# A change to a kernel

A Trainium2 kernel in raw Bass. Each change is traced through the code before it is run; then its result is given, and at the end why.

## The kernel

This version passes the check below. Parts that the changes do not touch are left out, as marked.

~~~python
from contextlib import ExitStack
import concourse.bass as bass
from concourse import mybir
ALU = mybir.AluOpType
ACT = mybir.ActivationFunctionType
F32 = mybir.dt.float32
BF16 = mybir.dt.bfloat16
F16 = mybir.dt.float16
I32 = mybir.dt.int32
P = 128
D = 128
H = 4
C = D // H
HC = C + 1
GATW = H * HC
BIG = 1.5e38
NEG_SLOPE, GAT_EPS = 0.2, 1e-16
LN_EPS, BN_EPS, STD_EPS, PNA_DELTA = 1e-5, 1e-5, 1e-30, 2.5
GAT, PNA = "gat", "pna"
KINDS = [GAT, GAT, GAT, PNA]
SLOTS = 4
BT = 5
GAT_SMALL = 19
ROWS_SLOTS = 2
G, W = 512, 16
GJ = G // P
HOTS = 4
CONVS = 4
STATES = 6
DENSE_T = 32
# ... lines 31 to 56 left out
    def gathered(self, rnd):
        return self.gathers0 + self.by_dma * 16 + rnd * (self.by_dma * 16)
    def updated(self, rnd, s):
        n = self.group_updates
        return rnd * (SLOTS * n) + (self.steps0 + (s + 1) * n)
def build(nc, x, src, dst, W0, b0, Ws, Wd, att_s, att_d, gat_b, M_w, M_b, U_w, U_b, gamma, beta,
          W1n, W1r, b1, W2n, W2r, b2, out):
    N, E = x.shape[0], src.shape[0]
    NT = 25
    NN = P * NT
    NB = NT // BT
    TAIL = N - (NT - 1) * P
    MID = N // 2
    LANE = 784
    EP = P * LANE
    LAST_LANE = E - (P - 1) * LANE
    assert 0 < TAIL <= P and 0 < LAST_LANE <= LANE and LANE % (14 * SLOTS) == 0
    nT = NN // W
    nC = EP // G
    CP = nC // 2
    nS = nC + nT - 1
    STEPS = -(-nS // STATES) * STATES
    QW = NT * W
    DUMP = nT + 4
    LAST_PAIR = E - (CP - 1) * 2 * G
    assert nC == 2 * CP and (nC - 1) * G < E and 0 < LAST_PAIR <= 2 * G and STEPS < 4 * P
    blocks = [(a, min(DENSE_T, nT - a)) for a in range(0, nT, DENSE_T)]
    NBK = len(blocks)
    TPB = DENSE_T * W // P
    def tiles(b):
        return range(TPB * b, min(TPB * b + TPB, NT))
    passes = []
    for n, kind in enumerate(KINDS):
        passes.append(Pass(n, kind, LANE, passes[-1] if passes else None))
    GMAX = max(SLOTS * p.steps * p.step_w for p in passes)
    RMAX = max(ROWS_SLOTS * p.steps * p.state_w for p in passes)
    TW = max(p.table_w for p in passes)
    with ExitStack() as ctx:
        def sb(name, shape, dt=F32):
            return ctx.enter_context(nc.sbuf_tensor(name, shape, dt))
        def ps(name, shape):
            return ctx.enter_context(nc.psum_tensor(name, shape, F32))
        def sem(name):
            return ctx.enter_context(nc.semaphore(name))
        table_d = {w: nc.dram_tensor(f"table{w}", (NN, w), F32).ap() for w in {p.table_w for p in passes}}
        rows_d = {w: nc.dram_tensor(f"rows{w}", (EP, w), F32).ap() for w in {p.state_w for p in passes}}
        start_ad_d = nc.dram_tensor("start_ad", (EP + NN, H), F32).ap()
        pe_src_d = nc.dram_tensor("pe_src_d", (LANE // 14 * P,), F16).ap()
        edge_d = nc.dram_tensor("edge_d", (nC, 3 * G), F16).ap()
        A_d = nc.dram_tensor("A_d", (DUMP + STEPS, P, QW), F32).ap()
        SIDE = GMAX + RMAX
        SIDE_W = max(LANE * H, NT * (GATW + H))
        TAB = SIDE + SIDE_W
        TAB_W = NT * 3 * TW // 2
        ROOT = TAB + TAB_W
        ABUF = DENSE_T * QW
        U = 2 * ABUF
        MB = U + NT * D
        BIGW = max(ROOT + NT * D, MB + 2 * DENSE_T * W)
        big = sb("big", [P, BIGW])
        xt = sb("xt", [P, NT, D])
        hT = sb("hT", [P, NT, P])
        pick = sb("pick", [P, NN])
        src_i = sb("src_i", [P, LANE], I32)
        dst_i = sb("dst_i", [P, LANE], I32)
        keep_all = sb("keep", [P, 2, LANE + 1])
        keep = keep_all[:, :, 0:LANE]
        fresh = sb("fresh", [P, LANE], BF16)
        src_win = sb("src_win", [P, SLOTS, 14], I32)
        keep_win = sb("keep_win", [P, SLOTS, 2, 14])
# ... lines 127 to 129 left out
        before = sb("before", [P, P])
# ... lines 131 to 134 left out
        same = sb("same", [P, 2, P])
# ... lines 136 to 158 left out
        eps = sb("eps", [P, 2])
        span8 = sb("span8", [P, LANE], BF16)
        e_b = sb("e_b", [P, 15, H])
        top_b = sb("top_b", [P, 14, H])
# ... lines 163 to 170 left out
        Z = sb("Z", [P, 4 * D])
# ... lines 172 to 183 left out
        ring = big[:, 0:SIDE]
        side = big[:, SIDE:SIDE + SIDE_W]
        table_s = big[:, TAB:TAB + TAB_W].bitcast(BF16).rearrange("p (t c w) -> p t c w", c=3, w=TW)
        root = big[:, ROOT:ROOT + NT * D].rearrange("p (t d) -> p t d", d=D)
        u = big[:, U:U + NT * D].rearrange("p (t d) -> p t d", d=D)
        assert TAB + TAB_W <= MB and ROOT >= U
        abuf = [big[:, z * ABUF:(z + 1) * ABUF].rearrange("p (b q) -> p b q", q=QW) for z in range(2)]
        mb = [big[:, MB + z * DENSE_T * W:MB + (z + 1) * DENSE_T * W] for z in range(2)]
        h1 = pick[:].rearrange("p (t d) -> p t d", d=D)
        def words(at, n):
            return big[:, at:at + n]
        src_g = words(0, 2 * G).bitcast(I32)
        dst_g = words(2 * G, 2 * G).bitcast(I32)
        part_i = [words((2 + k) * 2 * G, 2 * G).bitcast(I32) for k in range(4)]
        dlow = words(12 * G, 2 * G)
        edge_s = words(14 * G, 3 * G).bitcast(F16).rearrange("p (a f e) -> p a f e", a=2, f=3)
        edge_t = words(17 * G, 6 * G).bitcast(F16).rearrange("p (k f e) -> p k f e", k=4, f=3)
        q_t = words(23 * G, 2 * G).bitcast(F16).rearrange("p (k e) -> p k e", k=4)
# ... lines 202 to 212 left out
        T_c = words(32 * G + QW // 2 + P // 2 + 16, 4)
        assert 33 * G <= SIDE
        hot_q = words(0, HOTS * GJ * QW // 2).bitcast(BF16).rearrange("p (z j q) -> p z j q", z=HOTS, j=GJ)
        hot_l = words(8 * G, HOTS * GJ * P // 2).bitcast(BF16).rearrange("p (z j q) -> p z j q", z=HOTS, j=GJ)
        state_a = words(10 * G, STATES * QW).rearrange("p (z q) -> p z q", z=STATES)
        assert HOTS * GJ * QW // 2 <= 8 * G and 10 * G + STATES * QW <= 17 * G
        qT = words(TAB, 4 * G).rearrange("p (j t) -> p j t", j=GJ)
        loT = words(TAB + 4 * G, 2 * G).bitcast(BF16).rearrange("p (j t) -> p j t", j=GJ)
        assert TAB + 8 * G <= U
        dist = words(MB, 2 * QW).bitcast(BF16).rearrange("p (z q) -> p z q", z=4)
        w_raw = pick[:, 0:16 * D].rearrange("p (k d) -> p k d", d=D)
# ... lines 224 to 226 left out
        PS = LANE // 14
# ... lines 228 to 232 left out
        def gathered_rows(p, s):
            n = p.steps * p.step_w
            return ring[:, s * n:(s + 1) * n].rearrange("p (k w) -> p k w", w=p.step_w)
        def state_rows(p, r):
            n = p.steps * p.state_w
            return ring[:, GMAX + r * n:GMAX + (r + 1) * n].rearrange("p (k w) -> p k w", w=p.state_w)
        def ytab(p):
            return ring[:, 0:NT * p.table_w].rearrange("p (t w) -> p t w", w=p.table_w)
        aggT = ring[:, NT * 4 * D:NT * 4 * D + 8 * P].rearrange("p (a w) -> p a w", a=2)
        mean_sq = ring[:, NT * 4 * D + 8 * P:NT * 4 * D + 8 * P + BT * D].rearrange("p (t d) -> p t d", d=D)
        rest = ring[:, NT * (TW + D):NT * (2 * TW + D)].rearrange("p (t w) -> p t w", w=TW)
        assert NT * (2 * TW + D) <= GMAX and NT * 4 * D + 8 * P + BT * D <= SIDE and NT * 4 * D <= ABUF
        spans = [keep_all[:, 1, 1:LANE + 1], dst_i[:].bitcast(BF16)[:, 0:LANE],
                 dst_i[:].bitcast(BF16)[:, LANE:2 * LANE], span8[:]]
        def ends(p):
            return ring[:, 0:NT * p.state_w].rearrange("p (t w) -> p t w", w=p.state_w)
        def pick_t(t):
            return pick[:, P * t:P * t + P]
        ad_lane = side[:, 0:LANE * H].rearrange("p (j h) -> p j h", h=H)
        crossed = side[:, 0:NT * (GATW + H)].rearrange("p (t w) -> p t w", w=GATW + H)
        hbn = side[:, 0:NT * D].rearrange("p (t w) -> p t w", w=D)
        cleared, edges_cleared = sem("cleared"), sem("edges_cleared")
        src_in, dst_in, x_in = sem("src_in"), sem("dst_in"), sem("x_in")
        src_g_in, dst_g_in = sem("src_g_in"), sem("dst_g_in")
        w_in = sem("w_in")
        zero_in = sem("zero_in")
        const_rdy = sem("const_rdy")
        const_step = sem("const_step")
        wT_ps, wT_rdy = sem("wT_ps"), sem("wT_rdy")
        dl_ps = sem("dl_ps")
        dve_chain = sem("dve_chain")
        dl_rdy = sem("dl_rdy")
        lanes_rdy = sem("lanes_rdy")
        part_rdy, field_rdy, edge_rdy, edge_out = sem("part_rdy"), sem("field_rdy"), sem("edge_rdy"), sem("edge_out")
        marks_rdy, mark_ps, chunk_rdy, chunk_ps = sem("marks_rdy"), sem("mark_ps"), sem("chunk_rdy"), sem("chunk_ps")
        blk_rdy, c_rdy, edge_t_in = sem("blk_rdy"), sem("c_rdy"), sem("edge_t_in")
# ... lines 269 to 319 left out
        biased, stored = sem("biased"), sem("stored")
        loads = [(w_raw[:, 0, :], W0), (w_raw[:, 1, :], M_w[:, 0:D]), (w_raw[:, 2, :], M_w[:, D:2 * D]),
                 (w_raw[:, 3:16, :], U_w.rearrange("o (k d) -> o k d", d=D)),
                 (w_att[:, :, 0:D], Ws.rearrange("l k n -> k l n")),
# ... lines 324 to 328 left out
                 (rowb[:, BG:BG + 3, :], gat_b.partition_broadcast(P))]
        loads += [(rowb[:, n, :], v.partition_broadcast(P))
                  for n, v in ((B0, b0), (BM, M_b), (BU, U_b), (BGAM, gamma), (BBET, beta), (B1, b1), (B2, b2))]
        def dense_weights(m):
            if m == 0:
                return wT[:, 0, :], wT[:, 0, :]
            return w_sage[:, m - 1, 0:D], w_sage[:, m - 1, D:2 * D]
        block = ctx.enter_context(nc.Block())
        @block.sync
        def _(sp):
            def by_tiles(dram, t0, t1):
                return dram[t0 * P:t1 * P, :].rearrange("(t p) w -> p t w", p=P)
            edge_pairs = 2 * G
            sp.wait_ge(edges_cleared, 1)
            sp.dma_start(dst_g[0:CP - 1, :], dst[0:(CP - 1) * edge_pairs].rearrange("(p j) -> p j", j=edge_pairs)).then_inc(dst_g_in, 16)
            sp.dma_start(dst_g[CP - 1:CP, 0:LAST_PAIR],
                         dst[(CP - 1) * edge_pairs:E].rearrange("(a j) -> a j", a=1)).then_inc(dst_g_in, 16)
            sp.wait_ge(edges_cleared, 2)
            sp.dma_start(src_g[0:CP - 1, :], src[0:(CP - 1) * edge_pairs].rearrange("(p j) -> p j", j=edge_pairs)).then_inc(src_g_in, 16)
            sp.dma_start(src_g[CP - 1:CP, 0:LAST_PAIR],
                         src[(CP - 1) * edge_pairs:E].rearrange("(a j) -> a j", a=1)).then_inc(src_g_in, 16)
            sp.wait_ge(cleared, 1)
            sp.dma_start(xt[:, 0:NT - 1, :], by_tiles(x, 0, NT - 1)).then_inc(x_in, 16)
            sp.dma_start(xt[0:TAIL, NT - 1, :], x[(NT - 1) * P:N, :]).then_inc(x_in, 16)
            for to, frm in loads:
                sp.dma_start(to, frm).then_inc(w_in, 16)
            sp.wait_ge(cleared, 2)
            sp.dma_start(src_i[0:P - 1, :], src[0:(P - 1) * LANE].rearrange("(p j) -> p j", j=LANE)).then_inc(src_in, 16)
            sp.dma_start(src_i[P - 1:P, 0:LAST_LANE],
                         src[(P - 1) * LANE:E].rearrange("(a j) -> a j", a=1)).then_inc(src_in, 16)
            sp.wait_ge(cleared, 3)
            sp.dma_start(dst_i[0:P - 1, :], dst[0:(P - 1) * LANE].rearrange("(p j) -> p j", j=LANE)).then_inc(dst_in, 16)
            sp.dma_start(dst_i[P - 1:P, 0:LAST_LANE],
                         dst[(P - 1) * LANE:E].rearrange("(a j) -> a j", a=1)).then_inc(dst_in, 16)
            sp.wait_ge(edges_cleared, 3)
            sp.dma_start(start_ad_d[0:EP, :].rearrange("(p j) h -> p (j h)", p=P),
                         side[:, 0:LANE * H]).then_inc(zero_in, 16)
            sp.wait_ge(edge_rdy, 3)
            sp.dma_start(edge_d.rearrange("(p a) w -> p a w", a=2),
                         edge_s[0:CP, :, :, :].rearrange("p a f e -> p a (f e)")).then_inc(edge_out, 16)
            sp.wait_ge(blk_rdy, 1)
            with sp.Fori(0, STEPS // STATES, 1) as rnd:
                for z in range(STATES):
                    sp.wait_ge(state_rdy, rnd * STATES + (z + 1))
                    to = sp.value_load(blk[0:1, bass.ds(rnd * STATES + z, 1)], min_val=0, max_val=DUMP + STEPS - 1)
                    sp.dma_start(A_d[bass.ds(to, 1), :, :].rearrange("b p q -> p (b q)"),
                                 state_a[:, z, :]).then_inc(state_out[z], 16)
            for z in range(STATES):
                sp.wait_ge(state_out[z], 16 * (STEPS // STATES))
            def load_counts(m, b):
                a, n = blocks[b]
                at = NBK * m + b
                z = (at + 1) % 2
                if at >= 2:
                    sp.wait_ge(dense_ps, at - 1)
                if m == 0 and b >= 2:
                    sp.wait_ge(red_rdy, b - 1)
                sp.dma_start(abuf[z][:, 0:n, :], A_d[a:a + n, :, :].rearrange("b p q -> p b q")).then_inc(a_in[z], 16)
            sp.wait_ge(zero_in, 16)
            for b in range(NBK):
                load_counts(0, b)
# ... lines 390 to 392 left out
            for p in passes:
                for b in range(NB):
                    sp.wait_ge(y_rdy, 2 * NT * p.number + 2 * BT * (b + 1))
                    sp.dma_start(by_tiles(table_d[p.table_w], BT * b, BT * (b + 1)),
                                 ytab(p)[:, BT * b:BT * (b + 1), :]).then_inc(table_out, 16)
                if p.kind == GAT:
                    sp.wait_ge(ad_scattered, 16 * NT * (p.number + 1))
                    sp.dma_start(ad_lane, start_ad_d[0:EP, :].rearrange("(p j) h -> p j h", p=P)).then_inc(ad_in, 16)
                lanes = rows_d[p.state_w].rearrange("(p j) w -> p j w", j=LANE)
                def broadcast(rnd, s):
                    sp.dma_start(src_bc[:, s % 2, :], pe_src_d[bass.ds(
                        rnd * (SLOTS * P) + s * P, P)].partition_broadcast(P)).then_inc(src_bc_in[s % 2], 16)
                if p.by_pe and p.number:
                    sp.wait_ge(is_src_rdy, p.hots0)
                if p.by_pe:
                    broadcast(0, 0)
                    broadcast(0, 1)
                def store(rnd, final=False):
                    for s in range(SLOTS):
                        if p.by_pe and not (final and s >= SLOTS - 2):
                            sp.wait_ge(is_src_rdy, rnd * (p.hots * SLOTS) + (p.hots0 + p.hots * (s + 1)))
                            broadcast(rnd, s + 2)
                        sp.wait_ge(updated, p.updated(rnd, s))
                        sp.dma_start(lanes[:, bass.ds(rnd * (SLOTS * p.steps) + s * p.steps, p.steps), :],
                                     state_rows(p, s % ROWS_SLOTS)).then_inc(rows_out[s % ROWS_SLOTS], 16)
# ... lines 418 to 427 left out
            for b in range(NBK):
                sp.wait_ge(node_out, 2 * NT + tiles(b)[-1] + 1)
                if b < NBK - 1:
                    sp.dma_start(by_tiles(out, TPB * b, TPB * b + TPB), xt[:, TPB * b:TPB * b + TPB, :]).then_inc(stored, 16)
                else:
                    sp.dma_start(out[(NT - 1) * P:N, :], xt[0:TAIL, NT - 1, :]).then_inc(stored, 16)
            sp.wait_ge(stored, 16 * NBK)
            sp.wait_ge(zero_in, 16)
            sp.wait_ge(table_out, 16 * NB * len(passes))
            for r in range(ROWS_SLOTS):
                sp.wait_ge(rows_out[r], passes[-1].rows0 + passes[-1].groups // ROWS_SLOTS * 16)
        @block.gpsimd
        def _(pool):
            pool.memset(dst_g, NN).then_inc(edges_cleared, 1)
            pool.memset(src_g, 0).then_inc(edges_cleared, 1)
            pool.memset(side, 0.0).then_inc(edges_cleared, 1)
            pool.memset(ident[:], 0.0).then_inc(const_step, 1)
            pool.memset(before[:], 0.0).then_inc(const_step, 1)
            pool.wait_ge(const_step, 2)
            pool.affine_select(out=ident[:], in_=ident[:], compare_op=ALU.not_equal, fill=1.0, base=0,
                               pattern=[[-1, P]], channel_multiplier=1).then_inc(const_rdy, 1)
            pool.affine_select(out=before[:], in_=before[:], compare_op=ALU.is_ge, fill=1.0, base=0,
                               pattern=[[-1, P]], channel_multiplier=1).then_inc(const_rdy, 1)
            pool.iota(iota_t, [[1, G]], base=0, channel_multiplier=0,
                      allow_small_or_imprecise_dtypes=True).then_inc(const_rdy, 1)
            pool.iota(chunk_id[:], [[1, 2]], base=0, channel_multiplier=2,
                      allow_small_or_imprecise_dtypes=True).then_inc(const_rdy, 1)
            pool.iota(step_id[:], [[P, 4]], base=0, channel_multiplier=1,
                      allow_small_or_imprecise_dtypes=True).then_inc(const_rdy, 1)
            pool.iota(lane_last[:], [[LANE, 2]], base=LANE, channel_multiplier=LANE,
                      allow_small_or_imprecise_dtypes=True).then_inc(const_rdy, 1)
            pool.iota(node_id[:], [[P, NT]], base=0, channel_multiplier=1,
# ... lines 460 to 464 left out
            pool.wait_ge(c_rdy, 1)
            pool.wait_ge(edge_out, 16)
            for k in range(4):
                pool.indirect_dma_start(out=edge_t[:, k, :, :].rearrange("p f e -> p (f e)"), out_offset=None, in_=edge_d,
                                        in_offset=bass.IndirectOffsetOnAxis(ap=c_i[:, k:k + 1], axis=0)
                                        ).then_inc(edge_t_in, 16)
            for p in passes:
                g = p.number
                if p.kind == GAT:
                    if g:
                        pool.wait_ge(ad_in, 16 * g)
                    else:
                        pool.wait_ge(zero_in, 16)
                        pool.wait_ge(index_rdy, 2)
                    for t in range(NT):
# ... lines 480 to 518 left out
        def _(act):
            def deviations(n):
                for b in range(NB):
                    at = slice(BT * b, BT * (b + 1))
                    act.wait_ge(var_rdy, NB * n + b + 1)
                    nc.scalar.activation(rstd[:, at], mv[:, at, 1], ACT.Sqrt, bias=eps[:, 0:1]).then_inc(std_rdy, 1)
            def normalize(n):
                for b in range(NB):
                    act.wait_ge(norm_rdy, NB * n + b + 1)
                    for t in range(BT * b, BT * (b + 1)):
                        ins = nc.scalar.activation(u[:, t, :], xt[:, t, :], ACT.Relu, bias=shift[:, t:t + 1],
                                                   scale=rstd[:, t:t + 1])
                    ins.then_inc(u_rdy, 1)
            def keep_hT(stage):
                for b in range(7):
                    k = min(4, NT - 4 * b)
                    act.wait_ge(hT_ps, 7 * stage + b + 1)
                    nc.scalar.activation(hT[:, 4 * b:4 * b + k, :],
                                         psT[b % 2][:, 0:k * P].rearrange("f (t n) -> f t n", n=P),
                                         ACT.Relu).then_inc(hT_rdy, 1)
            def sums_out(m, b):
                at = NBK * m + b
                n = blocks[b][1] * W
                act.wait_ge(dense_ps, at + 1)
                if at >= 2:
                    act.wait_ge(node_out_ps, NT * ((at - 2) // NBK) + tiles((at - 2) % NBK)[-1] + 1)
                nc.scalar.copy(mb[at % 2][:, 0:n], psT[at % 2][:, 0:n]).then_inc(mb_rdy, 1)
            act.wait_ge(part_rdy, 1)
            nc.scalar.copy(edge_s[:, :, 0, :], part_i[0].rearrange("p (a e) -> p a e", a=2)).then_inc(edge_rdy, 1)
            act.wait_ge(part_rdy, 2)
            nc.scalar.copy(edge_s[:, :, 2, :], part_i[3].rearrange("p (a e) -> p a e", a=2)).then_inc(edge_rdy, 1)
            deviations(0)
            normalize(0)
            for k in range(4):
                act.wait_ge(loT_ps, k + 1)
                nc.scalar.copy(loT[:, :, k * P:(k + 1) * P],
                               psT[1][:].rearrange("p (j t) -> p j t", j=GJ)).then_inc(loT_rdy, 1)
            act.wait_ge(qT_rdy, 4)
            for t in range(STEPS + 1):
                if t < STEPS:
# ... lines 559 to 577 left out
            for p in passes:
# ... lines 579 to 588 left out
                def window(rnd, s):
                    at = bass.ds(rnd * (SLOTS * p.steps) + s * p.steps, p.steps)
                    z = s % SLOTS
                    nc.scalar.copy(src_win[:, z, 0:p.steps], src_i[:, at]).then_inc(src_rdy, 1)
                    nc.scalar.copy(keep_win[:, z, :, 0:p.steps], keep[:, :, at]).then_inc(keep_rdy, 1)
                def fetch(rnd, s, final=False):
                    if not p.by_pe or final and s == SLOTS:
                        return
                    act.wait_ge(fetched, rnd * SLOTS + (p.pe_groups0 + s + 1))
                    z = s % SLOTS
                    if type(rnd) is not int or rnd > 0 or s >= SLOTS:
                        act.wait_ge(updated, p.updated(rnd - 1, s))
                    rows = gathered_rows(p, z)
                    for k in range(p.by_pe):
                        ins = nc.scalar.copy(rows[:, p.by_dma + k, p.gather_at:p.gather_at + p.table_w],
                                             psY[k][:, 0:p.table_w])
                    ins.then_inc(fetched_rdy, 1)
# ... lines 606 to 619 left out
                def group(rnd, s, final):
                    if not (final and s >= SLOTS - 2):
                        if type(rnd) is not int or rnd > 0 or s >= 2:
                            act.wait_ge(gathered[(s - 2) % SLOTS], p.gathered(rnd if s >= 2 else rnd - 1))
                            act.wait_ge(updated, p.updated(rnd, s - 2))
                        window(rnd, s + 2)
                    if p.kind == GAT:
                        act.wait_ge(small, rnd * (GAT_SMALL * SLOTS) + (p.small0 + GAT_SMALL * s + 16))
                        nc.scalar.activation(cw_b[:], d_b[:], ACT.Exp).then_inc(exp_rdy, 1)
                        fetch(rnd, s + 1, final)
                        if not (final and s >= SLOTS - 2):
                            one_hots(rnd, s + 2)
                    else:
                        rows = gathered_rows(p, s)
                        act.wait_ge(gathered[s], p.gathered(rnd))
                        nc.scalar.activation(rows[:, :, 0:D], rows[:, :, D:2 * D], ACT.Square).then_inc(sq_rdy, 1)
                        nc.scalar.mul(rows[:, :, 2 * D:3 * D], rows[:, :, D:2 * D], -1.0).then_inc(sq_rdy, 1)
                if p.number:
                    act.wait_ge(updated, p.steps0 - 1)
                else:
                    act.wait_ge(src_in, 32)
                    act.wait_ge(lanes_rdy, 2)
                window(0, 0)
                window(0, 1)
                if p.by_pe:
                    act.wait_ge(split_rdy, p.splits0 + 5)
                    act.wait_ge(table_out, 16 * NB * (p.number + 1))
                    one_hots(0, 0)
                    act.wait_ge(ad_scattered, 16 * NT * (g + 1))
                    fetch(0, 0)
                    one_hots(0, 1)
                for s in range(SLOTS):
                    group(0, s, False)
# ... lines 653 to 699 left out
        def _(pe):
            def to_features(stage):
                for b in range(7):
                    if b >= 2:
                        pe.wait_ge(hT_rdy, 7 * stage + b - 1)
                    pe.wait_ge(u_rdy, NB * stage + min(4 * b + 3, NT - 1) // BT + 1)
                    for t in range(4 * b, min(4 * b + 4, NT)):
                        ins = nc.tensor.transpose(psT[b % 2][:, (t % 4) * P:(t % 4 + 1) * P], u[:, t, :], ident[:])
                    ins.then_inc(hT_ps, 1)
            def neighbour_sums(m, b, rows):
                at = NBK * m + b
                n = blocks[b][1]
                pe.wait_ge(a_in[(at + 1) % 2], 16 * (at // 2 + 1))
                if at >= 2:
                    pe.wait_ge(mb_rdy, at - 1)
                for s in range(NT):
                    ins = nc.tensor.matmul(psT[at % 2][:, 0:n * W].rearrange("f (b w) -> f b w", w=W), rows[:, s, :],
                                           abuf[(at + 1) % 2][:, 0:n, W * s:W * s + W], start=(s == 0), stop=(s == NT - 1))
                ins.then_inc(dense_ps, 1)
            def node_outputs(m, b):
                at = NBK * m + b
                neigh, own = dense_weights(m)
                pe.wait_ge(mb_rdy, at + 1)
                for t in tiles(b):
                    i = NT * m + t
                    if i >= 2:
                        pe.wait_ge(node_out, i - 1)
                    k = t - TPB * b
                    nc.tensor.matmul(psY[i % 2][:, 0:D], mb[at % 2][:, k * P:(k + 1) * P], neigh, start=True, stop=True)
                    nc.tensor.matmul(psY[i % 2][:, D:2 * D], hT[:, t, :], own, start=True, stop=True).then_inc(node_out_ps, 1)
            pe.wait_ge(const_rdy, 9)
            pe.wait_ge(marks_rdy, 1)
            for a in range(2):
                ins = nc.tensor.matmul(psH[:], ones[0:CP, :], marks[0:CP, a, :], start=(a == 0), stop=(a == 1))
            ins.then_inc(mark_ps, 1)
            pe.wait_ge(chunk_rdy, 1)
            for k in range(4):
                ins = nc.tensor.matmul(psS[:, k:k + 1], chunk1[:, k * P:(k + 1) * P], ident[:, 0:1], start=True, stop=True)
            ins.then_inc(chunk_ps, 1)
            pe.wait_ge(w_in, 16 * len(loads))
            for b in range(4):
                if b >= 2:
# ... lines 742 to 802 left out
            for p in passes:
# ... lines 804 to 811 left out
                def fetch(rnd):
                    for s in range(SLOTS):
                        for k in range(p.by_pe):
# ... lines 815 to 817 left out
                            for t in range(NT):
# ... lines 819 to 821 left out
                                for c in range(3):
                                    ins = nc.tensor.matmul(psY[k][:, 0:p.table_w], is_src[:, t, k * P:(k + 1) * P],
                                                           table_s[:, t, c, 0:p.table_w],
                                                           start=(t == 0 and c == 0), stop=(t == NT - 1 and c == 2))
                        ins.then_inc(fetched, 1)
                pe.wait_ge(y_rdy, 2 * NT * (p.number + 1))
# ... lines 828 to 843 left out
                for k in range(parts):
                    frm = lane_x[:, k, :] if p.kind == GAT else state_rows(p, 1)[:, p.steps - 1, k * D:(k + 1) * D]
                    ins = nc.tensor.transpose(psL[:, k * P:(k + 1) * P], frm, ident[:])
                ins.then_inc(laneT_ps, 1)
                pe.wait_ge(laneS_rdy, p.number + 1)
# ... lines 849 to 857 left out
                if p.kind == PNA:
                    pe.wait_ge(node_rdy, NT * (p.number + 1))
                    def node_sum(t):
                        n = P if t < NT - 1 else TAIL
                        pe.wait_ge(pna_rdy, t + 1)
                        return nc.tensor.matmul(psS[:, 0:D], ones[0:n, :], hbn[0:n, t, :], start=(t == 0), stop=(t == NT - 1))
                    for t in range(NT + 1):
# ... lines 865 to 873 left out
                        if t >= 1:
# ... lines 875 to 877 left out
                            pe.wait_ge(aggT_rdy, v + 1)
                            for k, c in enumerate((3, 0, 1, 2)):
                                ins = nc.tensor.matmul(psY[v % 2][:, 0:3 * D].rearrange("n (f d) -> n f d", d=D),
                                                       aggT[:, v % 2, k * P:(k + 1) * P], wT[:, 4 + c:16:4, :],
# ... lines 882 to 887 left out
                    for t in range(NT):
                        n = P if t < NT - 1 else TAIL
                        pe.wait_ge(bn_sq_in, t // BT + 1)
                        ins = nc.tensor.matmul(psS[:, D:2 * D], ones[0:n, :], root[0:n, t, :], start=(t == 0), stop=(t == NT - 1))
# ... lines 892 to 894 left out
            def back_to_features(b):
                bank = [psL, psZ][b % 2]
                if b >= 2:
                    pe.wait_ge(h1T_rdy, b - 1)
                pe.wait_ge(h1_rdy, tiles(b)[-1] + 1)
                for t in tiles(b):
                    k = t - TPB * b
                    ins = nc.tensor.transpose(bank[:, k * P:(k + 1) * P], h1[:, t, :], ident[:])
                ins.then_inc(h1T_ps, 1)
# ... lines 904 to 917 left out
        def _(dve):
            v = nc.vector
            chain = [0]
            def link(ins):
                chain[0] += 1
                ins.then_inc(dve_chain, 1)
                dve.wait_ge(dve_chain, chain[0])
            def over_heads(a, n):
                return a.unsqueeze(len(a.shape)).broadcast_to(list(a.shape) + [n])
            def over_feats(a):
                return a.unsqueeze(2).broadcast_to([P, a.shape[1], D])
            def over_tiles(a, n):
                return a.unsqueeze(1).broadcast_to([P, n, D])
            def moments(b):
                for t in range(BT * b, BT * (b + 1)):
                    ins = v.bn_stats(stats[:, t, :], xt[:, t, :])
                link(ins)
                for t in range(BT * b, BT * (b + 1)):
                    ins = v.bn_aggr(mv[:, t, :], stats[:, t, :])
                ins.then_inc(var_rdy, 1)
            def scales(norm):
                for b in range(NB):
                    at = slice(BT * b, BT * (b + 1))
                    dve.wait_ge(std_rdy, NB * norm + b + 1)
                    link(v.reciprocal(rstd[:, at], rstd[:, at]))
                    v.scalar_tensor_tensor(shift[:, at], mv[:, at, 0], -1.0, rstd[:, at],
                                           ALU.mult, ALU.mult).then_inc(norm_rdy, 1)
            v.memset(xt[:], 0.0).then_inc(cleared, 1)
            v.memset(src_i[:], 0).then_inc(cleared, 1)
            v.memset(dst_i[:], N).then_inc(cleared, 1)
            v.memset(eps[:, 0:1], LN_EPS)
            v.memset(eps[:, 1:2], STD_EPS)
            v.memset(carry[:], 0.0)
            link(v.memset(ones[:], 1.0))
            def fields():
                dve.wait_ge(dst_g_in, 32)
                v.tensor_single_scalar(part_i[0], dst_g, 4, op=ALU.arith_shift_right).then_inc(part_rdy, 1)
                v.tensor_single_scalar(part_i[1], dst_g, W - 1, op=ALU.bitwise_and).then_inc(field_rdy, 1)
                dve.wait_ge(src_g_in, 32)
                v.tensor_single_scalar(part_i[3], src_g, P - 1, op=ALU.bitwise_and).then_inc(part_rdy, 1)
                v.tensor_single_scalar(part_i[2], src_g, 7, op=ALU.arith_shift_right).then_inc(field_rdy, 1)
                dve.wait_ge(field_rdy, 1)
                v.tensor_scalar(dlow, part_i[1], 1.0, None, ALU.add).then_inc(field_rdy, 1)
                dve.wait_ge(field_rdy, 3)
                v.scalar_tensor_tensor(edge_s[:, :, 1, :], part_i[2].rearrange("p (a e) -> p a e", a=2), float(W),
                                       dlow.rearrange("p (a e) -> p a e", a=2), ALU.mult, ALU.add).then_inc(edge_rdy, 1)
            def path():
                dve.wait_ge(part_rdy, 1)
                dve.wait_ge(const_rdy, 9)
                link(v.tensor_copy(pos[:, 0:2], part_i[0].rearrange("p (a e) -> p a e", a=2)[:, :, 0]))
                link(v.tensor_scalar(pos[:, 2:4], chunk_id[:], 1.0, None, ALU.min))
                link(v.tensor_tensor(pos[:, 0:2], pos[:, 0:2], pos[:, 2:4], ALU.mult))
                link(v.tensor_tensor(pos[:, 0:2], pos[:, 0:2], chunk_id[:], ALU.add))
                for a in range(2):
                    ins = v.tensor_scalar(marks[:, a, :], iota_t, pos[:, a:a + 1], None, ALU.is_equal)
                ins.then_inc(marks_rdy, 1)
                v.tensor_copy(ident_h[:], ident[:])
                dve.wait_ge(mark_ps, 1)
                link(v.tensor_copy(mark, psH[:]))
                v.tensor_tensor_scan(chunk1, ones[:, 0:1].broadcast_to([P, G]), mark, 0.0, ALU.mult, ALU.add).then_inc(chunk_rdy, 1)
                dve.wait_ge(chunk_rdy, 1)
                link(v.scalar_tensor_tensor(blk_t[:, 0:STEPS], chunk1[:, 0:STEPS], float(DUMP - 1), mark[:, 1:STEPS + 1],
                                            ALU.add, ALU.mult))
                link(v.tensor_tensor(blk_t[:, 0:STEPS], blk_t[:, 0:STEPS], iota_t[:, 0:STEPS], ALU.add))
                link(v.scalar_tensor_tensor(blk_t[:, 0:STEPS], blk_t[:, 0:STEPS], 1.0, chunk1[:, 0:STEPS],
                                            ALU.add, ALU.subtract))
                dve.wait_ge(chunk_ps, 1)
                link(v.tensor_scalar(c_f, psS[:, 0:4], -1.0, None, ALU.add))
                v.tensor_copy(c_i, c_f).then_inc(c_rdy, 1)
                v.tensor_copy(blk[:, 0:STEPS], blk_t[:, 0:STEPS]).then_inc(blk_rdy, 1)
                link(v.tensor_tensor(T_c, step_id[:], c_f, ALU.subtract))
            def columns():
                dve.wait_ge(edge_t_in, 64)
                for k in range(4):
                    v.scalar_tensor_tensor(q_t[:, k, :], edge_t[:, k, 0, :], T_c[:, k:k + 1], edge_t[:, k, 1, :],
                                           ALU.is_equal, ALU.mult).then_inc(q_rdy, 1)
                for k in range(4):
                    dve.wait_ge(qT_ps, k + 1)
                    v.tensor_copy(qT[:, :, k * P:(k + 1) * P],
                                  psT[0][:].rearrange("p (j t) -> p j t", j=GJ)).then_inc(qT_rdy, 1)
            def counts():
                link(v.memset(state_a[:, STATES - 1, :], 0.0))
                def hots(t):
                    if t >= HOTS:
                        dve.wait_ge(conv_ps, t - HOTS + 1)
                    v.tensor_tensor(hot_l[:, t % HOTS, :, :], iota_l.unsqueeze(1).broadcast_to([P, GJ, P]),
                                    loT[:, :, t:t + 1].broadcast_to([P, GJ, P]), ALU.is_equal)
                    for j in range(GJ - 1):
                        ins = v.tensor_scalar(hot_q[:, t % HOTS, j, :], iota_q, qT[:, j, t:t + 1], None, ALU.is_equal)
                    ins.then_inc(hot_v, 1)
# ... lines 1008 to 1021 left out
            def weights():
                for b in range(4):
                    dve.wait_ge(wT_ps, b + 1)
                    v.tensor_copy(wT[:, 4 * b:4 * b + 4, :],
                                  psT[b % 2][:].rearrange("p (k d) -> p k d", d=D)).then_inc(wT_rdy, 1)
                dve.wait_ge(w_in, 16 * len(loads))
                link(v.tensor_tensor(att_sb[:, 0, :, :], att_sb[:, 0, :, :], w_att[:, :, 0:D], ALU.mult))
                link(v.tensor_tensor(att_sb[:, 1, :, :], att_sb[:, 1, :, :], w_d, ALU.mult))
                for k in range(2):
                    for n in range(3):
                        link(v.reduce_sum(w_att[:, n, D + H * k:D + H * (k + 1)],
                                          att_sb[:, k, n, :].rearrange("p (h c) -> p h c", h=H), mybir.AxisListType.X))
            def lanes():
                dve.wait_ge(src_in, 32)
                link(v.tensor_scalar(node_c[:], node_id[:], -float(MID), None, ALU.add))
                v.tensor_scalar(lane_x[:, 0, 0:PS], src_i[:].rearrange("p (g n) -> p g n", n=14)[:, :, 13], -float(MID), None,
                                ALU.add).then_inc(pe_cols, 1)
                dve.wait_ge(dst_in, 32)
                v.tensor_copy(dlast[:, 0, :], dst_i[:, LANE - 1:LANE].broadcast_to([P, P])).then_inc(dl_rdy, 1)
                link(v.memset(keep[:, 0, 0:1], 0.0))
                link(v.tensor_tensor(keep[:, 0, 1:LANE], dst_i[:, 1:LANE], dst_i[:, 0:LANE - 1], ALU.is_equal))
                link(v.tensor_scalar(keep[:, 1, :], keep[:, 0, :], -0.5, 2 * BIG, ALU.add, ALU.mult))
                link(v.tensor_scalar(fresh[:], keep[:, 0, :], -1.0, 1.0, ALU.mult, ALU.add))
                v.tensor_copy(dfirst_i[:], dst_i[:, 0:1]).then_inc(lanes_rdy, 1)
                dve.wait_ge(lanes_rdy, 1)
                dve.wait_ge(pe_src_ps, 1)
                v.tensor_copy(pe_src, psS[0:PS, 0:P]).then_inc(pe_src_rdy, 1)
                dve.wait_ge(dl_ps, 1)
                link(v.tensor_copy(dlast[:, 1, :], psH[:, 0:P]))
                link(v.memset(same[:, 0, 0:1], 0.0))
                link(v.tensor_tensor(same[:, 0, 1:P], dlast[:, 1, 1:P], dlast[:, 1, 0:P - 1], ALU.is_equal))
                link(v.tensor_scalar(same[:, 1, :], same[:, 0, :], -0.5, 2 * BIG, ALU.add, ALU.mult))
                link(v.memset(e_b[:, 14, :], -BIG))
                link(v.memset(keep_all[:, 1, LANE:LANE + 1], -BIG))
                for i in range(1, 4):
                    n = 2 ** (i - 1)
                    link(v.memset(spans[i][:, LANE - n:LANE], -BIG))
                    ins = v.tensor_tensor(spans[i][:, 0:LANE - n], spans[i - 1][:, 0:LANE - n],
                                          spans[i - 1][:, n:LANE], ALU.min)
                    if i < 3:
                        link(ins)
                ins.then_inc(lanes_rdy, 1)
            fields()
            path()
            weights()
            dve.wait_ge(x_in, 32)
            for b in range(NB):
                moments(b)
            scales(0)
            columns()
            counts()
            lanes()
            dve.wait_ge(lanes_rdy, 2)
            def degrees(b):
                n = blocks[b][1]
                dve.wait_ge(a_in[(b + 1) % 2], 16 * (b // 2 + 1))
                if b >= 2:
                    dve.wait_ge(deg_ps, b - 1)
                v.reduce_sum(reds[b % 2][:, 0:n * W].rearrange("p (b w) -> p b w", w=W),
                             abuf[(b + 1) % 2][:, 0:n, :].rearrange("p b (s w) -> p b w s", w=W),
                             mybir.AxisListType.X).then_inc(red_rdy, 1)
# ... lines 1083 to 1103 left out
            def outputs(m, b):
                for t in tiles(b):
                    i = NT * m + t
                    dve.wait_ge(node_out_ps, i + 1)
                    pt, o = psY[i % 2], xt[:, t, :]
                    neigh, own = pt[:, 0:D], pt[:, D:2 * D]
                    z = lane_s[:, t % 4, :]
# ... lines 1111 to 1123 left out
            for b in range(NBK + 1):
                if b < NBK:
                    degrees(b)
                if b:
                    segments(b - 1)
                    outputs(0, b - 1)
                    while normed < NB and BT * normed + BT - 1 <= tiles(b - 1)[-1]:
                        dve.wait_ge(node_out, BT * (normed + 1))
                        moments(normed)
# ... lines 1133 to 1142 left out
            v.tensor_copy(end_i[:], tmp[:, 1, :]).then_inc(index_rdy, 1)
            link(v.tensor_scalar(tmp[:, 2, :], node_id[:], float(EP), None, ALU.add))
            link(v.tensor_tensor(tmp[:, 2, :], tmp[:, 2, :], nohas[:], ALU.mult))
            link(v.tensor_tensor(tmp[:, 0, :], start[:], has[:], ALU.mult))
# ... lines 1147 to 1156 left out
            for p in passes:
# ... lines 1158 to 1162 left out
                def split(b):
                    if p.by_pe and 1 <= b <= 5:
                        at = slice(5 * b - 5, 5 * b)
                        dve.wait_ge(hi_rdy, p.splits0 + b)
                        dve.wait_ge(y_rdy, 2 * NT * p.number + 10 * b)
                        v.tensor_tensor(rest[:, at, 0:w], y[:, at, :], table_s[:, at, 0, 0:w], ALU.subtract).then_inc(rest_rdy, 1)
                    if p.by_pe and b >= 2:
                        at = slice(5 * b - 10, 5 * b - 5)
                        dve.wait_ge(mid_rdy, p.splits0 + b - 1)
                        v.tensor_tensor(table_s[:, at, 2, 0:w], rest[:, at, 0:w], table_s[:, at, 1, 0:w],
                                        ALU.subtract).then_inc(split_rdy, 1)
# ... lines 1174 to 1189 left out
                if p.kind == GAT:
# ... lines 1191 to 1197 left out
                    link(v.memset(m_b[:, 0, :], 0.0))
                if p.kind == GAT and g == 2:
                    link(v.tensor_tensor(xt[:], xt[:], over_tiles(rowb[:, BG + g, :], NT), ALU.add))
                if p.kind == PNA:
                    dve.wait_ge(y_rdy, 2 * NT * (p.number + 1))
                    link(v.tensor_tensor(root[:], root[:], over_feats(has[:]), ALU.mult))
                    link(v.tensor_tensor(xt[:], xt[:], over_tiles(rowb[:, BBET, :], NT), ALU.add))
                    for t in range(NT):
                        dve.wait_ge(own_ps, t + 1)
# ... lines 1207 to 1213 left out
                def group(rnd, s, final=False):
# ... lines 1215 to 1224 left out
                    if p.kind == GAT:
                        s0 = p.small0 + GAT_SMALL * s
                        sat = rnd * (GAT_SMALL * SLOTS)
                        def after(n):
                            dve.wait_ge(small, sat + (s0 + n))
# ... lines 1230 to 1233 left out
                        v.scalar_tensor_tensor(e, e, NEG_SLOPE, e, ALU.mult, ALU.max).then_inc(small, 1)
                        frm = e_b
                        for i in range(4):
                            far = 2 ** i
                            n = p.steps + 1 - far if i == 0 else p.steps - far
                            linked = spans[i][:, bass.ds(rnd * (SLOTS * p.steps) + s * p.steps, n)]
                            after(2 + 2 * i)
                            v.tensor_tensor(far_b[:, 0:n, :], frm[:, far:far + n, :], over_heads(linked, H),
                                            ALU.min).then_inc(small, 1)
                            after(3 + 2 * i)
                            v.tensor_tensor(top_b[:, 0:n, :], frm[:, 0:n, :], far_b[:, 0:n, :], ALU.max).then_inc(small, 1)
                            frm = top_b
                        after(10)
                        for h in range(H):
# ... lines 1248 to 1291 left out
                if p.kind == GAT:
                    lastrow = state_rows(p, 1)[:, p.steps - 1, :]
                    sums = lastrow[:, 0:GATW].rearrange("p (h c) -> p h c", h=H)
                    for k, a in enumerate((sums[:, :, 0:C], sums[:, :, C:HC].broadcast_to([P, H, C]),
                                           over_heads(lastrow[:, GATW:GATW + H], C))):
                        v.tensor_copy(lane_x[:, k, :].rearrange("p (h c) -> p h c", h=H), a).then_inc(laneL_rdy, 1)
# ... lines 1298 to 1412 left out
            dve.wait_ge(u_rdy, NB * 6)
            v.tensor_tensor(xt[:], xt[:], over_tiles(rowb[:, B2, :], NT), ALU.add).then_inc(biased, 1)
            for b in range(NBK):
                outputs(1, b)
# ... lines 1417 to 1419 left out
_INS = ["x", "src", "dst", "L0_gnn_W", "L0_gnn_b", "L1_gnn_Ws", "L1_gnn_Wd", "L1_gnn_att_s", "L1_gnn_att_d", "L1_gnn_b",
        "L2_gnn_M_w", "L2_gnn_M_b", "L2_gnn_U_w", "L2_gnn_U_b", "L2_gnn_bn_gamma", "L2_gnn_bn_beta",
        "L3_gnn_W1_neigh", "L3_gnn_W1_root", "L3_gnn_b1", "L3_gnn_W2_neigh", "L3_gnn_W2_root", "L3_gnn_b2"]
def kernel(**inputs):
# ... lines 1424 to 1429 left out
    for name in _INS:
        a = _np.ascontiguousarray(inputs[name])
        arrays[f"in_{name}_dram"] = a
        args.append(nc.dram_tensor(f"in_{name}_dram", a.shape, _mybir.dt.from_np(a.dtype), kind="ExternalInput").ap())
    x = inputs["x"]
    args.append(nc.dram_tensor("out_0_dram", tuple(x.shape), _mybir.dt.float32, kind="ExternalOutput").ap())
# ... lines 1436 to 1439 left out
~~~

## The check

Each version is built for the chip and then run in the instruction-level simulator with its race detector on. The run must end, and the outputs must be finite and agree with the reference within bounds. A version can fail by a data race, a semaphore race, a deadlock, NaN or inf, wrong values, a read of memory that it has not written, or a refusal by the build. The simulator fills memory that was never written with NaN and refuses most reads of bytes that still belong to an earlier tile.

## Change 1, to the kernel above

~~~diff
--- before.py
+++ after.py
@@ -79,6 +79,8 @@
     QW = NT * W
     DUMP = nT + 4
     LAST_PAIR = E - (CP - 1) * 2 * G
+    LATE = 96
+    assert (CP - 1) // 16 * 16 == CP - 2 == LATE and LAST_PAIR % 16 == 0 and LAST_LANE % 16 == 0
     assert nC == 2 * CP and (nC - 1) * G < E and 0 < LAST_PAIR <= 2 * G and STEPS < 4 * P
     blocks = [(a, min(DENSE_T, nT - a)) for a in range(0, nT, DENSE_T)]
     NBK = len(blocks)
@@ -251,7 +253,7 @@
         ad_lane = side[:, 0:LANE * H].rearrange("p (j h) -> p j h", h=H)
         crossed = side[:, 0:NT * (GATW + H)].rearrange("p (t w) -> p t w", w=GATW + H)
         hbn = side[:, 0:NT * D].rearrange("p (t w) -> p t w", w=D)
-        cleared, edges_cleared = sem("cleared"), sem("edges_cleared")
+        cleared, side_cleared = sem("cleared"), sem("side_cleared")
         src_in, dst_in, x_in = sem("src_in"), sem("dst_in"), sem("x_in")
         src_g_in, dst_g_in = sem("src_g_in"), sem("dst_g_in")
         w_in = sem("w_in")
@@ -338,34 +340,32 @@
         def _(sp):
             def by_tiles(dram, t0, t1):
                 return dram[t0 * P:t1 * P, :].rearrange("(t p) w -> p t w", p=P)
-            edge_pairs = 2 * G
-            sp.wait_ge(edges_cleared, 1)
-            sp.dma_start(dst_g[0:CP - 1, :], dst[0:(CP - 1) * edge_pairs].rearrange("(p j) -> p j", j=edge_pairs)).then_inc(dst_g_in, 16)
-            sp.dma_start(dst_g[CP - 1:CP, 0:LAST_PAIR],
-                         dst[(CP - 1) * edge_pairs:E].rearrange("(a j) -> a j", a=1)).then_inc(dst_g_in, 16)
-            sp.wait_ge(edges_cleared, 2)
-            sp.dma_start(src_g[0:CP - 1, :], src[0:(CP - 1) * edge_pairs].rearrange("(p j) -> p j", j=edge_pairs)).then_inc(src_g_in, 16)
-            sp.dma_start(src_g[CP - 1:CP, 0:LAST_PAIR],
-                         src[(CP - 1) * edge_pairs:E].rearrange("(a j) -> a j", a=1)).then_inc(src_g_in, 16)
-            sp.wait_ge(cleared, 1)
+            pair = 2 * G
+            whole = (CP - 1) // 16 * 16
+            for to, frm, done in ((dst_g, dst, dst_g_in), (src_g, src, src_g_in)):
+                sp.dma_start(to[0:whole, :], frm[0:whole * pair].rearrange("(p j) -> p j", j=pair)).then_inc(done, 16)
             sp.dma_start(xt[:, 0:NT - 1, :], by_tiles(x, 0, NT - 1)).then_inc(x_in, 16)
-            sp.dma_start(xt[0:TAIL, NT - 1, :], x[(NT - 1) * P:N, :]).then_inc(x_in, 16)
-            for to, frm in loads:
-                sp.dma_start(to, frm).then_inc(w_in, 16)
-            sp.wait_ge(cleared, 2)
-            sp.dma_start(src_i[0:P - 1, :], src[0:(P - 1) * LANE].rearrange("(p j) -> p j", j=LANE)).then_inc(src_in, 16)
-            sp.dma_start(src_i[P - 1:P, 0:LAST_LANE],
-                         src[(P - 1) * LANE:E].rearrange("(a j) -> a j", a=1)).then_inc(src_in, 16)
+            for n, (to, frm, done) in enumerate(((dst_g, dst, dst_g_in), (src_g, src, src_g_in))):
+                sp.wait_ge(cleared, n + 1)
+                for r, k in ((whole, pair), (CP - 1, LAST_PAIR)):
+                    sp.dma_start(to[r:r + 1, 0:k].rearrange("p (a j) -> p a j", a=16),
+                                 frm[r * pair:r * pair + k].rearrange("(p a j) -> p a j", p=1, a=16)).then_inc(done, 16)
             sp.wait_ge(cleared, 3)
-            sp.dma_start(dst_i[0:P - 1, :], dst[0:(P - 1) * LANE].rearrange("(p j) -> p j", j=LANE)).then_inc(dst_in, 16)
-            sp.dma_start(dst_i[P - 1:P, 0:LAST_LANE],
-                         dst[(P - 1) * LANE:E].rearrange("(a j) -> a j", a=1)).then_inc(dst_in, 16)
-            sp.wait_ge(edges_cleared, 3)
-            sp.dma_start(start_ad_d[0:EP, :].rearrange("(p j) h -> p (j h)", p=P),
-                         side[:, 0:LANE * H]).then_inc(zero_in, 16)
+            for p0, p1 in ((0, TAIL // 16 * 16), (TAIL // 16 * 16, TAIL)):
+                sp.dma_start(xt[p0:p1, NT - 1, :], x[(NT - 1) * P + p0:(NT - 1) * P + p1, :]).then_inc(x_in, 16)
+            for n, (to, frm, done) in enumerate(((src_i, src, src_in), (dst_i, dst, dst_in))):
+                for p0, p1 in ((0, LATE), (LATE, LATE + 16), (LATE + 16, P - 1)):
+                    if p0 == LATE:
+                        sp.wait_ge(cleared, n + 4)
+                    sp.dma_start(to[p0:p1, :], frm[p0 * LANE:p1 * LANE].rearrange("(p j) -> p j", j=LANE)).then_inc(done, 16)
+                sp.dma_start(to[P - 1:P, 0:LAST_LANE].rearrange("p (a j) -> p a j", a=16),
+                             frm[(P - 1) * LANE:E].rearrange("(p a j) -> p a j", p=1, a=16)).then_inc(done, 16)
             sp.wait_ge(edge_rdy, 3)
             sp.dma_start(edge_d.rearrange("(p a) w -> p a w", a=2),
                          edge_s[0:CP, :, :, :].rearrange("p a f e -> p a (f e)")).then_inc(edge_out, 16)
+            sp.wait_ge(side_cleared, 1)
+            sp.dma_start(start_ad_d[0:EP, :].rearrange("(p j) h -> p (j h)", p=P),
+                         side[:, 0:LANE * H]).then_inc(zero_in, 16)
             sp.wait_ge(blk_rdy, 1)
             with sp.Fori(0, STEPS // STATES, 1) as rnd:
                 for z in range(STATES):
@@ -438,9 +438,7 @@
                 sp.wait_ge(rows_out[r], passes[-1].rows0 + passes[-1].groups // ROWS_SLOTS * 16)
         @block.gpsimd
         def _(pool):
-            pool.memset(dst_g, NN).then_inc(edges_cleared, 1)
-            pool.memset(src_g, 0).then_inc(edges_cleared, 1)
-            pool.memset(side, 0.0).then_inc(edges_cleared, 1)
+            pool.memset(side, 0.0).then_inc(side_cleared, 1)
             pool.memset(ident[:], 0.0).then_inc(const_step, 1)
             pool.memset(before[:], 0.0).then_inc(const_step, 1)
             pool.wait_ge(const_step, 2)
@@ -543,6 +541,8 @@
                 if at >= 2:
                     act.wait_ge(node_out_ps, NT * ((at - 2) // NBK) + tiles((at - 2) % NBK)[-1] + 1)
                 nc.scalar.copy(mb[at % 2][:, 0:n], psT[at % 2][:, 0:n]).then_inc(mb_rdy, 1)
+            for to, frm in loads:
+                act.dma_start(to, frm).then_inc(w_in, 16)
             act.wait_ge(part_rdy, 1)
             nc.scalar.copy(edge_s[:, :, 0, :], part_i[0].rearrange("p (a e) -> p a e", a=2)).then_inc(edge_rdy, 1)
             act.wait_ge(part_rdy, 2)
@@ -637,7 +637,7 @@
                 if p.number:
                     act.wait_ge(updated, p.steps0 - 1)
                 else:
-                    act.wait_ge(src_in, 32)
+                    act.wait_ge(src_in, 64)
                     act.wait_ge(lanes_rdy, 2)
                 window(0, 0)
                 window(0, 1)
@@ -942,18 +942,20 @@
                     link(v.reciprocal(rstd[:, at], rstd[:, at]))
                     v.scalar_tensor_tensor(shift[:, at], mv[:, at, 0], -1.0, rstd[:, at],
                                            ALU.mult, ALU.mult).then_inc(norm_rdy, 1)
-            v.memset(xt[:], 0.0).then_inc(cleared, 1)
-            v.memset(src_i[:], 0).then_inc(cleared, 1)
-            v.memset(dst_i[:], N).then_inc(cleared, 1)
+            v.memset(dst_g[LATE:P, :], NN).then_inc(cleared, 1)
+            v.memset(src_g[LATE:P, :], 0).then_inc(cleared, 1)
+            v.memset(xt[:, NT - 1, :], 0.0).then_inc(cleared, 1)
+            v.memset(src_i[LATE:P, :], 0).then_inc(cleared, 1)
+            v.memset(dst_i[LATE:P, :], N).then_inc(cleared, 1)
             v.memset(eps[:, 0:1], LN_EPS)
             v.memset(eps[:, 1:2], STD_EPS)
             v.memset(carry[:], 0.0)
             link(v.memset(ones[:], 1.0))
             def fields():
-                dve.wait_ge(dst_g_in, 32)
+                dve.wait_ge(dst_g_in, 48)
                 v.tensor_single_scalar(part_i[0], dst_g, 4, op=ALU.arith_shift_right).then_inc(part_rdy, 1)
                 v.tensor_single_scalar(part_i[1], dst_g, W - 1, op=ALU.bitwise_and).then_inc(field_rdy, 1)
-                dve.wait_ge(src_g_in, 32)
+                dve.wait_ge(src_g_in, 48)
                 v.tensor_single_scalar(part_i[3], src_g, P - 1, op=ALU.bitwise_and).then_inc(part_rdy, 1)
                 v.tensor_single_scalar(part_i[2], src_g, 7, op=ALU.arith_shift_right).then_inc(field_rdy, 1)
                 dve.wait_ge(field_rdy, 1)
@@ -1032,11 +1034,11 @@
                         link(v.reduce_sum(w_att[:, n, D + H * k:D + H * (k + 1)],
                                           att_sb[:, k, n, :].rearrange("p (h c) -> p h c", h=H), mybir.AxisListType.X))
             def lanes():
-                dve.wait_ge(src_in, 32)
+                dve.wait_ge(src_in, 64)
                 link(v.tensor_scalar(node_c[:], node_id[:], -float(MID), None, ALU.add))
                 v.tensor_scalar(lane_x[:, 0, 0:PS], src_i[:].rearrange("p (g n) -> p g n", n=14)[:, :, 13], -float(MID), None,
                                 ALU.add).then_inc(pe_cols, 1)
-                dve.wait_ge(dst_in, 32)
+                dve.wait_ge(dst_in, 64)
                 v.tensor_copy(dlast[:, 0, :], dst_i[:, LANE - 1:LANE].broadcast_to([P, P])).then_inc(dl_rdy, 1)
                 link(v.memset(keep[:, 0, 0:1], 0.0))
                 link(v.tensor_tensor(keep[:, 0, 1:LANE], dst_i[:, 1:LANE], dst_i[:, 0:LANE - 1], ALU.is_equal))
@@ -1064,7 +1066,7 @@
             fields()
             path()
             weights()
-            dve.wait_ge(x_in, 32)
+            dve.wait_ge(x_in, 48)
             for b in range(NB):
                 moments(b)
             scales(0)
~~~

### Trace

1. The hunks, in order.
   - Constants: `LATE = 96` and an assert over CP, LAST_PAIR and LAST_LANE.
   - Semaphores: `edges_cleared` becomes `side_cleared`.
   - Sync queue: loads of dst_g, src_g, xt, src_i and dst_i are split differently, with new waits. The weight loads leave this queue, and the `start_ad_d` store moves behind the `edge_d` store.
   - Pool: the memsets of dst_g and src_g go; side's memset now increments `side_cleared`.
   - Activation queue: it issues `loads` first. Its `src_in` wait goes from 32 to 64.
   - Vector: five partial memsets on `cleared`. The waits become dst_g_in 48, src_g_in 48, src_in 64, dst_in 64 and x_in 48.

2. The assert. EP = 128*784 = 100352, nC = 196, CP = 98. (97//16)*16 = 96 = CP-2 = LATE holds. LAST_PAIR = E - 97*1024 = E - 99328 and LAST_LANE = E - 99568. The two differ by 240, a multiple of 16, so both conditions hold together when E is a multiple of 16. The shapes are not printed. The kernel's bounds give 99840 < E <= 100352, and the name says r32; E = 100000 with N = 3125 fits both, giving 672 = 16*42 and 432 = 16*27. The assert holds under that reading.

3. Coverage of dst_g. The first transfer fills rows 0..95 from dst[0:98304]. With `whole` = 96, the inner loop takes (96, 1024), reading 98304..99327, then (97, 672), reading 99328..99999. Row 97 from column 672 on and rows 98..127 keep NN from `v.memset(dst_g[LATE:P, :], NN)`. Every byte that `fields` reads, all 128 rows, has a writer. src_g follows the same arithmetic with fill 0.

4. Does the unguarded transfer into rows 0..95 race with a clear? The clear now starts at partition 96, so the bytes are disjoint. Pool no longer touches dst_g. Pool's side memset begins at SIDE, and `assert 33 * G <= SIDE` keeps it clear of words 0..4G. No printed writer precedes the transfer on those rows.

5. Order of the clear against the late rows. Vector increments `cleared` in program order: dst_g 1, src_g 2, xt 3, src_i 4, dst_i 5. Sync runs `sp.wait_ge(cleared, n + 1)`: n = 0 waits for 1 before dst_g rows 96 and 97, n = 1 waits for 2 before src_g rows. These match the memsets that own the bytes.

6. Does Vector's read of rows 98..127 have an ordering edge from Vector's own memset, which has no link? `dve.wait_ge(dst_g_in, 48)` needs all three transfers of 16. Two are issued only after `cleared` reached 1, which is the memset's completion, so the edge is transitive. A partial-count hazard, where another transfer's early engine increments meet a wait, needs a wait below the total; 48 is the total. src_g_in likewise sums to 48.

7. xt. The transfer fills tiles 0..23 on all 128 partitions, so the dropped zeroing of those tiles leaves no hole. `v.memset(xt[:, NT - 1, :], 0.0)` touches only tile 24, disjoint columns. Sync waits `cleared` 3, then loads 0..47 and 48..52 at TAIL = 53. x_in totals 1 + 2 = 3 transfers, 48, and Vector waits for 48 before `moments(0)`.

8. src_i and dst_i, first, middle and last trips. Rows 0..95 go out before any wait on `cleared` 4 and miss the memset, which covers 96..127. At p0 = 96 the wait is n + 4: 4 for src_i, 5 for dst_i. Then come rows 96..111, 112..126 (15 rows), and row 127 with 432 elements in 16 runs of 27. Four transfers give 64. Vector waits for 64 in `lanes`; Activation waits for 64 plus lanes_rdy 2. The padding in row 127, columns 432..783, remains 0 in src_i and N in dst_i, as required by the later `is_equal` work.

9. Legality of new operands. The 16-way split stays inside one partition: `to[r:r+1, 0:k]` viewed as [1, 16, k/16], with no later dim stepping partitions. The Trainium skill's "DMA: Bandwidth & Descriptors" warns only about non-leading dims that step whole partitions; this is not such a view. Both sides have shape [1, 16, j]. The memsets start at partition 96, span 32 partitions, and sit in SBUF. NN = 3200 and N are exact in fp32.

10. Weight loads on the Activation queue. That queue may issue plain transfers by the same skill page. Formerly they followed `cleared` 1, hence the xt memset. Their printed targets are w_raw in pick, w_att and rowb. The removed waits protected only dst_g, src_g and xt, none of which shares bytes with these. Could something read a weight early? PE waits `w_in` 16*len(loads), and Vector waits the same before att_sb and w_att; the total is unchanged. The source lines 324 to 328 are left out, so their destinations are not judged. No wait precedes these issues, so Activation cannot block there.

11. The moved `start_ad_d` store. It needs `side_cleared` 1, which Pool posts without waiting for anything. Its source, side, must stay zero until read. The words arrays end by 33G <= SIDE; qT and loT start at TAB, past side; u and dist lie at U and beyond, and TAB+8G <= U. The first printed writer over side is `load_counts` into abuf, behind `sp.wait_ge(zero_in, 16)` on the same queue. Pool's first scatter into start_ad_d waits zero_in 16 too. Both consumers remain guarded.

12. Can the later position form a cycle? The store sits behind edge_rdy 3: two increments from Activation copies gated by part_rdy and one from Vector's `fields`. These depend on dst_g_in and src_g_in, all issued earlier on Sync. Vector's memsets wait on nothing. Pool waits for edge_out before its indirect loads, and edge_out is issued before the side wait. Nothing on the chain needs zero_in before Sync issues it.

13. Leftover users of the old counts. Printed waits on the removed `edges_cleared` are all replaced. Printed waits on src_in, dst_in, x_in and the two *_g_in are all raised to totals. Lines 460 to 464, 1083 to 1103 and others are left out and are not guessed at.

14. Weighing. The riskiest new access is the unguarded load into rows 0..95 beside Vector's clear of 96..127, together with the late rows. The partition split closes the first; `sp.wait_ge(cleared, n + 1)` and `sp.wait_ge(cleared, n + 4)` close the second. The counts 48, 64 and 48 equal the transfers issued. What remains is the unseen load destinations and the assumed E. The forecast is that the version passes.

Verdict before the run: it passes the check (chance of passing: 91 in 100).

### Result

The version passed the check. It also gave the right result on a Trainium2 chip.

## Why change 1 passed

A near version failed with a data race:

~~~text
RaceCondition: Serialization hazard (Pool instruction with Q7 core 0 writing SBUF partitions 96-111 then Pool instruction with Q7 core 6 writing SBUF partitions 96-111): the earlier instruction is Pool instruction #6 and engine Pool is only synchronized with Pool instructions through #4 when the current instruction issues; two Q7 cores both reading, or both writing, the same 16 SBUF partitions at the same time can corrupt data and hang the Pool engine (seen on trn2 hardware). Make the Pool engine wait for the earlier instruction's completion before it issues the current one.
Earlier instruction:
[cut]
~~~

From that version to this one (the hunks that bear on the fault; one other is left out):

~~~diff
--- before.py
+++ after.py
@@ -347,9 +347,9 @@
             sp.dma_start(xt[:, 0:NT - 1, :], by_tiles(x, 0, NT - 1)).then_inc(x_in, 16)
             for n, (to, frm, done) in enumerate(((dst_g, dst, dst_g_in), (src_g, src, src_g_in))):
-                sp.wait_ge(edges_cleared, n + 1)
+                sp.wait_ge(cleared, n + 1)
                 for r, k in ((whole, pair), (CP - 1, LAST_PAIR)):
                     sp.dma_start(to[r:r + 1, 0:k].rearrange("p (a j) -> p a j", a=16),
                                  frm[r * pair:r * pair + k].rearrange("(p a j) -> p a j", p=1, a=16)).then_inc(done, 16)
-            sp.wait_ge(cleared, 1)
+            sp.wait_ge(cleared, 3)
             for p0, p1 in ((0, TAIL // 16 * 16), (TAIL // 16 * 16, TAIL)):
                 sp.dma_start(xt[p0:p1, NT - 1, :], x[(NT - 1) * P + p0:(NT - 1) * P + p1, :]).then_inc(x_in, 16)
@@ -357,5 +357,5 @@
                 for p0, p1 in ((0, LATE), (LATE, LATE + 16), (LATE + 16, P - 1)):
                     if p0 == LATE:
-                        sp.wait_ge(cleared, n + 2)
+                        sp.wait_ge(cleared, n + 4)
                     sp.dma_start(to[p0:p1, :], frm[p0 * LANE:p1 * LANE].rearrange("(p j) -> p j", j=LANE)).then_inc(done, 16)
                 sp.dma_start(to[P - 1:P, 0:LAST_LANE].rearrange("p (a j) -> p a j", a=16),
@@ -364,5 +364,5 @@
             sp.dma_start(edge_d.rearrange("(p a) w -> p a w", a=2),
                          edge_s[0:CP, :, :, :].rearrange("p a f e -> p a (f e)")).then_inc(edge_out, 16)
-            sp.wait_ge(edges_cleared, 3)
+            sp.wait_ge(side_cleared, 1)
             sp.dma_start(start_ad_d[0:EP, :].rearrange("(p j) h -> p (j h)", p=P),
                          side[:, 0:LANE * H]).then_inc(zero_in, 16)
@@ -439,7 +439,5 @@
         @block.gpsimd
         def _(pool):
-            pool.memset(dst_g[LATE:P, :], NN).then_inc(edges_cleared, 1)
-            pool.memset(src_g[LATE:P, :], 0).then_inc(edges_cleared, 1)
-            pool.memset(side, 0.0).then_inc(edges_cleared, 1)
+            pool.memset(side, 0.0).then_inc(side_cleared, 1)
             pool.memset(ident[:], 0.0).then_inc(const_step, 1)
             pool.memset(before[:], 0.0).then_inc(const_step, 1)
@@ -945,4 +943,6 @@
                     v.scalar_tensor_tensor(shift[:, at], mv[:, at, 0], -1.0, rstd[:, at],
                                            ALU.mult, ALU.mult).then_inc(norm_rdy, 1)
+            v.memset(dst_g[LATE:P, :], NN).then_inc(cleared, 1)
+            v.memset(src_g[LATE:P, :], 0).then_inc(cleared, 1)
             v.memset(xt[:, NT - 1, :], 0.0).then_inc(cleared, 1)
             v.memset(src_i[LATE:P, :], 0).then_inc(cleared, 1)
~~~

The easiest place to break was the engine that clears the late rows. The near version kept `pool.memset(dst_g[LATE:P, :], NN)` and `pool.memset(src_g[LATE:P, :], 0)` directly before `pool.memset(side, 0.0)`. By the settled rule, Q7 cores are counted from the operand's start partition. A memset starting at 96 therefore gives 96-111 to core 0, while the full-height side memset gives them to core 6. That is the message's pair of cores. Likely the earlier instruction, #6, is the src_g memset and the later one is the side memset; the message does not name the tensors. Different columns do not help, because the message's rule concerns two cores on the same 16 partitions. The GPSIMD skill page adds that consecutive Pool instructions are no barrier between cores.

Here `v.memset(dst_g[LATE:P, :], NN)` and its src_g partner run on Vector, which has no Q7 cores. The printed Pool memsets left, side, `ident[:]` and `before[:]`, all start at partition 0, so each core keeps its own partitions.

The move also renumbers `cleared`: 1 dst_g, 2 src_g, 3 xt, 4 src_i, 5 dst_i. `sp.wait_ge(cleared, n + 1)`, `sp.wait_ge(cleared, 3)` and `sp.wait_ge(cleared, n + 4)` match that order, and `side_cleared` reaches 1 once.

The trace in hindsight. The forecast was right. Steps 3 to 8 decided it for the transfers, clears and counts. Step 4 notes "Pool no longer touches dst_g" but tests only bytes; the core hazard that this move avoids was never raised.

Step 8 is false in "Rows 0..95 go out before any wait on `cleared` 4": true for src_i, but dst_i's rows follow src_i's wait for 4 and precede only the wait for 5. Step 9 is false in "warns only about non-leading dims": the DMA page also warns of patterns running past a tensor's row. Here k is at most 1024 or 432, inside rows of 1024 and 784. Its "The memsets start at partition 96, span 32 partitions" holds for four of Vector's five; `v.memset(xt[:, NT - 1, :], 0.0)` starts at partition 0 and spans all 128, which is legal too.

Steps 2, 3, 7 and 8 assumed E = 100000 and N = 3125. The pass settles that the assert holds and that the unseen load targets raised no fault.

To carry over. When a Pool instruction is narrowed to start at a partition other than 0, recompute which Q7 core owns each 16 partitions and compare with its unsynchronized Pool neighbours, even when the bytes are disjoint. If the clear moves to another engine and its semaphore, renumber every wait, on the old semaphore and the new, that counts a later increment.
